# A change to a kernel

A Trainium2 kernel in raw Bass. Each change is traced through the code before it is run; then its result is given, and at the end why.

## The inputs

From the reference program:

~~~python
kernel_name = 'mk_xattn_ffn_d1_seqx_r4_10a197'
~~~

The reference program's inputs, by name, type and shape:

~~~text
x: float32 [16, 112, 256]
ctx_1024: float32 [16, 375, 256]
L0_xattn_w_sim: float32 [768]
L0_xattn_b_sim: float32 [1]
L0_xattn_W_qv: float32 [1024, 256]
L0_xattn_b_qv: float32 [256]
L0_ffn_ln1_w: float32 [4, 256]
L0_ffn_ln2_w: float32 [4, 256]
L0_ffn_wq: float32 [4, 256, 1024]
L0_ffn_wk: float32 [4, 256, 256]
L0_ffn_wv: float32 [4, 256, 256]
L0_ffn_wo: float32 [4, 1024, 256]
L0_ffn_wr: float32 [4, 256, 8]
L0_ffn_wg: float32 [4, 8, 256, 512]
L0_ffn_wu: float32 [4, 8, 256, 512]
L0_ffn_wd: float32 [4, 8, 512, 256]
~~~

## The kernel

This version passes the check below. Parts that the changes do not touch are left out, as marked.

~~~python
from contextlib import ExitStack
import concourse.bass as bass
from concourse import mybir
ALU = mybir.AluOpType
ACT = mybir.ActivationFunctionType
AX_X = mybir.AxisListType.X
F32 = mybir.dt.float32
BF16 = mybir.dt.bfloat16
U32 = mybir.dt.uint32
I32 = mybir.dt.int32
B, S, D = 16, 112, 256
CTX = 375
CR = 125
CB = CTX // CR
L, NH, NKV, HD = 4, 16, 4, 64
FF, E, TOPK = 512, 8, 2
KD = D // 128
GB = 4
GN = GB * S
# ... lines 20 to 24 left out
SLOT = 128
DECS = 5
PARTS = ((0, 9), (9, 16))
PN = max(z - a for a, z in PARTS)
WHOLE = -(-(PARTS[0][1] * S * TOPK - E * (SLOT - 1)) // SLOT)
NT = B * S * TOPK // SLOT + E - 1
# ... lines 31 to 36 left out
assert NT % 2 == 1 and WHOLE % 2 == 0
# ... lines 38 to 42 left out
C_ID, C_H = 0, 128
# ... lines 44 to 59 left out
def constants():
# ... lines 61 to 76 left out
    c[:, C_G:C_G + E] = SLOT * (WHOLE + np.arange(E))
# ... lines 78 to 84 left out
    return c
class Steps:
    def __init__(self, engine, sem, base):
        self.engine, self.sem, self.base, self.n = engine, sem, base, 0
    def __call__(self, instruction):
        self.n += 1
        instruction.then_inc(self.sem, 1)
        self.engine.wait_ge(self.sem, self.base + self.n)
def xattn_ffn(nc, x, ctx_1024, w_sim, b_sim, W_qv, b_qv, ln1_w, ln2_w, wq, wk, wv, wo, wr, wg, wu, wd, const, out):
    with ExitStack() as stack:
        def sb(name, shape, dt=F32):
            return stack.enter_context(nc.sbuf_tensor(name, shape, dt))
        def sem(name):
            return stack.enter_context(nc.semaphore(name))
# ... lines 99 to 104 stand in the diff
        wd_s = arena[:, 16384:24576]
        at = [0]
        def part(width, p=128):
            at[0] += width
            assert at[0] <= 24576
            return arena[0:p, at[0] - width:at[0]]
        dec = [part(CB * D, CR).rearrange("p (c d) -> p c d", c=CB) for _ in range(DECS)]
        decT = part(KD * CTX).rearrange("p (k j) -> p k j", k=KD)
        enc = part(B * D, S).rearrange("p (b d) -> p b d", b=B)
        encT = part(8 * KD * S).rearrange("p (b k i) -> p b k i", b=8, k=KD)
        hqT = part(4 * KD * S).rearrange("p (b k i) -> p b k i", b=4, k=KD)
        ehT = part(4 * KD * S).rearrange("p (b k i) -> p b k i", b=4, k=KD)
        e3T = part(KD * S).rearrange("p (k i) -> p k i", k=KD)
        attn = [part(CTX + 1, S) for _ in range(2)]
# ... lines 119 to 137 left out
        QKW = KD * (NH + NKV) * HD
        qk = sb("qk", [128, QKW + 10 * TN])
        q_flat = [qk[:, c * QKW:c * QKW + 8 * TN] for c in range(2)]
        qT = [q.rearrange("p (n t) -> p n t", n=8) for q in q_flat]
        k_flat = [qk[:, c * QKW + 8 * TN:c * QKW + 10 * TN] for c in range(2)]
        keys = [k.rearrange("p (x t) -> p x t", x=2) for k in k_flat]
        raw = qk[:, 0:KD * (NH + NKV) * HD].rearrange("p (k n) -> p k n", k=KD)
        xe = [sb(f"xe{u}", [128, D])[:, :] for u in range(2)]
        res_l = qk[0:S, 0:B * D].rearrange("p (b d) -> p b d", b=B)
        v_s = sb("v_s", [S, GB, NKV * HD])
        parena = sb("parena", [128, NH * S])
        prob = parena[0:S, :].rearrange("q (n k) -> q n k", n=NH)
        tarena = sb("tarena", [128, NKV * GN])
        probT = tarena[0:S, :].rearrange("k (n t) -> k n t", n=NKV)
# ... lines 152 to 161 stand in the diff
        cst = sb("cst", [128, C_END])
        ident = cst[:, C_ID:C_ID + 128]
        rows_b = sb("rows_b", [128, 2, S], BF16)
        causal_b = sb("causal_b", [128, 2, S], BF16)
        low_b = sb("low_b", [S, S], BF16)
        ones_b = sb("ones_b", [S, S], BF16)
        ln1T = sb("ln1T", [128, L + 1, KD])
        ln2T = sb("ln2T", [128, L, KD])
        wr_s = sb("wr_s", [128, L, KD, E])
        wsT = sb("wsT", [128, 3, KD])
        bsim = sb("bsim", [S, 1])
        lg = sb("lg", [S, 2, E])
        top = sb("top", [S, B, 8])
        idx = sb("idx", [S, B, 8], U32)
# ... lines 176 to 193 left out
        tef = sb("tef", [1, NK - WHOLE, 2 * E])
        tes = sb("tes", [1, NK - WHOLE])
        tew = sb("tew", [1, NK - WHOLE])
# ... lines 197 to 199 left out
        rsum = sb("rsum", [S, 2, NH])
        rrec = sb("rrec", [S, NH])
        gate = sb("gate", [S, 2, PN])
        er = sb("er", [128, 2, 2])
        g_tmp = sb("g_tmp", [S, GB + PN])
        ms1, r1 = sb("ms1", [S, GB]), sb("r1", [S, GB])
        ms2, r2 = sb("ms2", [S, B]), sb("r2", [S, PN])
        xsq = sb("xsq", [S, 2, D], BF16)
        ps = stack.enter_context(nc.psum_tensor("ps", [128, 8, 512], F32))
        ld_const, ld_const2, ld_xw, ld_ln = sem("ld_const"), sem("ld_const2"), sem("ld_xw"), sem("ld_ln")
        ld_dec = [sem(f"ld_dec{i}") for i in range(DECS)]
        ld_x = [sem(f"ld_x{i}") for i in range(4)]
        ld_wq = sem("ld_wq")
        ld_wo, ld_wv, ld_mw, ld_raw, aw_ready = (sem(n) for n in ("ld_wo", "ld_wv", "ld_mw", "ld_raw", "aw_ready"))
# ... lines 214 to 219 stand in the diff
        scattered = [sem(f"scattered{i}") for i in range(2)]
        c_bf, z_ready = sem("c_bf"), sem("z_ready")
        enc_ready, xT_done, decT_ready, encT_ready, e3_ready = (sem(n) for n in ("enc_ready", "xT_done", "decT_ready", "encT_ready", "e3_ready"))
        sim_done, max_ready, exp_done, rec_ready, attn_ready, aT_done, aT_ready, hq_done, hq_ready = (sem(n) for n in (
            "sim_done", "max_ready", "exp_done", "rec_ready", "attn_ready", "aT_done", "aT_ready", "hq_done", "hq_ready"))
        bt_top, bt_exp, bt_row, bt_col, hc_ready, wm_ready = (sem(n) for n in (
            "bt_top", "bt_exp", "bt_row", "bt_col", "hc_ready", "wm_ready"))
        eh_ready, xb_ready, p_done, r_ready, x_ready = (sem(n) for n in ("eh_ready", "xb_ready", "p_done", "r_ready", "x_ready"))
        p_v, p_qk, p_sc, p_pt, p_ot, p_wo, p_t2, p_lg, p_t1, p_rt = (sem(n) for n in (
            "p_v", "p_qk", "p_sc", "p_pt", "p_ot", "p_wo", "p_t2", "p_lg", "p_t1", "p_rt"))
        a_v, a_exp, a_pt, a_ot, a_sq1, a_xn1, a_t1, a_sq2, a_t2, a_rt = (sem(n) for n in (
            "a_v", "a_exp", "a_pt", "a_ot", "a_sq1", "a_xn1", "a_t1", "a_sq2", "a_t2", "a_rt"))
        d_rope, d_max, d_norm, d_wo, d_lg, d_x, d_yr, d_oh, d_rt, d_pos, d_te, d_out, d_gate = (sem(n) for n in (
# ... lines 233 to 239 stand in the diff
        ZP = 112
        zero = tarena[0:ZP, 0:5 * DX].rearrange("p (r d) -> p r d", r=5)
        rows = ZP * 5
        ZERO_STORES = HROWS // rows
        assert HROWS % rows == 0
        block = stack.enter_context(nc.Block())
        def bc(ap, axis, shape):
            return ap.unsqueeze(axis).to_broadcast(shape)
        def alone(engine):
            engine.sem_inc(passed, 1)
        def score_bank(b, p):
            return 2 * p if b else 2 - 2 * p
        def heads(b, p):
            n = score_bank(b, p)
            return ps[0:S, n:n + 2, 0:GN].rearrange("q n (h k) -> q n h k", k=S)
        @block.sync
        def _(sp):
# ... lines 257 to 279 left out
            sp.dma_start(ln1T[:, L, :], ln1_w[0].rearrange("(p k) -> p k", k=KD)).then_inc(ld_ln, 16)
            sp.dma_start(ln2T[:, :, :], ln2_w.rearrange("l (p k) -> p l k", k=KD)).then_inc(ld_ln, 16)
            sp.dma_start(wr_s[:, :, :, :], wr.rearrange("l (p k) e -> p l k e", k=KD)).then_inc(ld_ln, 16)
            def layer_of(a, l):
                return a[l] if isinstance(l, int) else a[bass.ds(l, 1)].rearrange("a r c -> (a r) c")
            def raw_weights(l):
                for w, c0, c1 in ((wq, 0, NH * HD), (wk, NH * HD, (NH + NKV) * HD)):
                    sp.dma_start(raw[:, :, c0:c1], layer_of(w, l).rearrange("(p k) n -> p k n", k=KD)).then_inc(ld_raw, 16)
            def value_weights(l):
                sp.dma_start(wv_s[:, :, :], layer_of(wv, l).rearrange("(p k) n -> p k n", k=KD)).then_inc(ld_wv, 16)
            def out_weights(l, piece):
                j, p = piece // 2, piece % 2
                quarter = layer_of(wo, l).rearrange("(p j i d) n -> j d p i n", p=2, j=2, i=4)[j]
                sp.dma_start(wo_s[64 * j:64 * j + 64, 4 * p:4 * p + 4, :], quarter[:, p]).then_inc(ld_wo, 16)
# ... lines 294 to 304 stand in the diff
            load_dec(7)
            load_dec(8)
            value_weights(0)
            for piece in range(4):
                load_dec(9 + piece)
                out_weights(0, piece)
            for b in range(13, B):
                load_dec(b)
            sp.wait_ge(st_zero, ZERO_STORES * 16)
            for u in range(2):
                sp.dma_start(sorted_y[u:u + 1, :], zero[u:u + 1, 0, 0:D]).then_inc(st_ye[u], 16)
            sp.wait_ge(r_ready, B)
            sp.dma_start(res_d, res).then_inc(st_res, 16)
            sp.wait_ge(x_ready, B)
            def layer_io(l, last):
# ... lines 320 to 325 left out
                def load_tile(T, u, peeled=False):
                    if not peeled:
                        sp.wait_ge(m_r, l * NT + T - 1)
                        alone(sp)
                    for c in range(4):
                        src = sorted_x[bass.ds((NT - 1) * SLOT - T * SLOT, SLOT), 64 * c:64 * c + 64]
                        sp.dma_start(xe[u][32 * c:32 * c + 32, :].rearrange("j (r x) -> j r x", r=4),
                                     src.rearrange("(r j) x -> j r x", r=4)).then_inc(ld_xe[u], 16)
                def load_factors(T, u, peeled=False):
                    if not peeled:
                        sp.wait_ge(m_h, l * NT + T - 1)
                        alone(sp)
                    sp.dma_start(er[:, u, :], sorted_x[bass.ds((NT - 1) * SLOT - T * SLOT, SLOT), D + 1:D + 3]).then_inc(ld_er[u], 16)
                def store_tile(T, u):
                    sp.wait_ge(m_y, l * NT + T + 1)
                    sp.dma_start(sorted_y[bass.ds(T * SLOT, SLOT), :], ye[u]).then_inc(st_ye[u], 16)
# ... lines 342 to 372 left out
                for i in range(2, WHOLE // 2 - 1):
                    pair(i)
                sp.wait_ge(scattered[1], (l + 1) * 16 * (B - PARTS[0][1]) * TOPK)
                alone(sp)
                with sp.Fori(WHOLE // 2 - 1, NT // 2 - 1) as i:
# ... lines 378 to 392 left out
        def _(pool):
            pool.memset(tarena[:, :], 0.0).then_inc(z_ready, 1)
# ... lines 395 to 399 left out
            assert ZERO_FROM >= 0
            eps = Steps(pool, g_eps, 0)
            def norm_factors(out, var, at=0):
                width = var.shape[-1]
                alone(pool)
# ... lines 405 to 420 left out
            def arrange_weights(n):
                pool.wait_ge(ld_raw, n * 16 * 2)
                alone(pool)
                for k in range(KD):
                    for h in range(2):
                        for a in range(2):
                            for p in range(2):
                                src = raw[:, k, 0:NH * HD].rearrange("x (p j i h a d) -> x p h a i j d", p=2, j=2, i=4, h=2, a=2)[:, p, h, a]
                                dst = wqk_s[:, k, 2 + 4 * p:6 + 4 * p, :].rearrange("x i (j a h d) -> x h a i j d", j=2, a=2, h=2)[:, h, a]
                                pool.tensor_copy(dst, src)
                            src = raw[:, k, NH * HD:(NH + NKV) * HD].rearrange("x (p j h a d) -> x h a p j d", p=2, j=2, h=2, a=2)[:, h, a]
                            dst = wqk_s[:, k, 0:2, :].rearrange("x p (j a h d) -> x h a p j d", j=2, a=2, h=2)[:, h, a]
                            last = pool.tensor_copy(dst, src)
                last.then_inc(aw_ready, 1)
            def gather(l, b):
                if b >= 2:
                    pool.wait_ge(d_yr, l * B + b - 1)
                alone(pool)
                for k in range(TOPK):
                    pool.indirect_dma_start(
                        out=y_in[:, b % 2, k, :], out_offset=None,
                        in_=sorted_y[0:FIRST * SLOT, :] if b < PARTS[0][1] else sorted_y,
                        in_offset=bass.IndirectOffsetOnAxis(ap=pos[:, b, k:k + 1], axis=0)).then_inc(gathered[b % 2], 16)
# ... lines 444 to 477 left out
            def scatter(h, b):
                for k in range(TOPK):
                    pool.indirect_dma_start(
                        out=sorted_x if h == 0 else sorted_x[0:HROWS - WHOLE * SLOT, :],
                        out_offset=bass.IndirectOffsetOnAxis(ap=pos_x[:, b, k:k + 1], axis=0),
                        in_=x_sb[:, b, :], in_offset=None).then_inc(scattered[h], 16)
            def scatter_first(l, a, z):
                if a == 0:
                    pool.wait_ge(d_pos, l * 2 + 1)
                    alone(pool)
                for b in range(a, z):
                    scatter(0, b)
            def move_rows(l):
# ... lines 491 to 493 left out
                alone(pool)
# ... lines 495 to 507 left out
            for i in range(-4, B + 4):
# ... lines 509 to 524 left out
                if ZERO_FROM <= i < B:
                    n = i - ZERO_FROM
                    pool.dma_start(sorted_x[rows * n:rows * n + rows, :].rearrange("(r p) d -> p r d", p=ZP), zero).then_inc(st_zero, 16)
# ... lines 528 to 540 left out
            for b in range(PARTS[0][1], B):
                i = b - PARTS[0][1]
                for k in range(TOPK):
                    pool.indirect_dma_start(
                        out=y_late[i][:, k, :], out_offset=None, in_=sorted_y,
                        in_offset=bass.IndirectOffsetOnAxis(ap=pos[:, b, k:k + 1], axis=0)).then_inc(late[i], 16)
        @block.tensor
        def _(pe):
            pe.wait_ge(ld_const, 16)
            def turn(b):
                pe.wait_ge(ld_dec[b % DECS], (b // DECS + 1) * 16)
                for k in range(KD):
                    for c in range(CB):
                        last = pe.transpose(ps[:, k, c * CR:c * CR + CR],
                                            dec[b % DECS][:, c, :].rearrange("p (m k) -> p k m", k=KD)[:, k], ident[0:CR, 0:CR])
                    last.then_inc(xT_done, 1)
                pe.wait_ge(enc_ready, b + 1)
                for k in range(KD):
                    last = pe.transpose(ps[:, 2, k * S:k * S + S],
                                        enc[:, b, :].rearrange("p (m k) -> p k m", k=KD)[:, k], ident[0:S, 0:S])
# ... lines 561 to 569 left out
            def batt_rows(m):
                pe.wait_ge(max_ready, 4 * m + 4)
                return pe.transpose(ps[0:2, 4, BT_ROW:BT_ROW + S], simmax[:, 2 * m:2 * m + 2], ident[0:S, 0:S])
            def batt_columns(m):
# ... lines 574 to 576 left out
                return pe.transpose(ps[0:S, 4, BT_COL:BT_COL + 2], batt_row, ident[0:2, 0:2])
# ... lines 578 to 585 left out
            def turn_attn(b):
                pe.wait_ge(attn_ready, b + 1)
                for c in range(CB):
                    last = pe.transpose(ps[0:CR, 4, c * S:c * S + S], attn[b % 2][:, c * CR:c * CR + CR], ident[0:S, 0:S])
# ... lines 590 to 616 left out
            def norm_turn(l, g, k, bank, at):
                if k == 0:
                    pe.wait_ge(a_xn1, l * B + 2 * g + 2)
                for u in range(2):
                    last = pe.transpose(ps[:, bank, at + u * S:at + u * S + S],
                                        xn1[:, u, :].rearrange("p (m k) -> p k m", k=KD)[:, k], ident[0:S, 0:S])
# ... lines 623 to 654 left out
            def layer(l, last_layer):
                def turn_probs(b, unit):
# ... lines 657 to 661 left out
                    for i in range(4):
                        last = pe.transpose(ps[0:S, 4 + j, i * S:i * S + S], prob[:, p * 8 + j * 4 + i, :], ident[0:S, 0:S])
# ... lines 664 to 675 left out
                def turn_x(b):
                    pe.wait_ge(d_wo, l * B + b + 1)
                    for k in range(KD):
                        last = pe.transpose(ps[:, 7, k * S:k * S + S],
                                            x_sb[:, b, 0:D].rearrange("p (m k) -> p k m", k=KD)[:, k], ident[0:S, 0:S])
# ... lines 681 to 687 left out
                def out_project(b, p):
                    pe.wait_ge(a_ot, l * 32 + 2 * b + p + 1)
                    for i in range(4):
                        last = pe.matmul(ps[0:S, 6, 0:D], oT[:, p, i * S:i * S + S], wo_s[:, 4 * p + i, :],
                                         start=(p == 0 and i == 0), stop=(p == 1 and i == 3))
                    if p:
                        last.then_inc(p_wo, 1)
                def count_rows(h, bank):
                    pe.wait_ge(d_oh, l * 2 + h + 1)
                    N = (PARTS[h][1] - PARTS[h][0]) * TOPK
                    out_w = (N + 1) * E
                    hot = oh_b[h][:, :, :].rearrange("p a e -> p (a e)")
                    pe.matmul(ps[0:S, bank, RANKS:RANKS + out_w], ones_b[:, :], hot[:, 0:out_w], start=True, stop=False)
                    for n in range(2, N + 1):
                        pe.matmul(ps[0:S, bank, RANKS + n * E:RANKS + out_w], ones_b[:, :], hot[:, E:E + out_w - n * E],
                                  start=False, stop=False)
                    pe.matmul(ps[0:S, bank, RANKS:RANKS + out_w], low_b[:, :], hot[:, E:E + out_w], start=False, stop=True).then_inc(p_rt, 1)
                wr_l = wr_s[:, bass.ds(l, 1), :, :].rearrange("p a k e -> p (a k) e")
                def up(T, u, e, w, bank, done):
                    for k in range(KD):
# ... lines 708 to 727 stand in the diff
                    return pe.value_load(tile_e[0:1, bass.ds(T, 1)], min_val=0, max_val=E - 1)
                def early_turns(T):
                    n = l + 1
                    if T == AHEAD + 3:
                        pe.wait_ge(d_rt, l * 2 + 2)
                        for k in range(KD):
                            norm_turn(n, 0, k, 7, k * TN)
                    if T == AHEAD + 7:
                        norm_turn(n, 1, 0, 5, 256)
                    if T == AHEAD + 8:
                        pe.wait_ge(a_t1, n * B + 3)
                        norm_turn(n, 1, 1, 5, 256)
                def early_heads(T):
                    n, m = l + 1, T - AHEAD - 3
# ... lines 742 to 748 left out
                def iteration(b):
                    g, odd = b // 2, b % 2
                    more = g + 1 < NP
                    if b:
# ... lines 753 to 766 left out
                        if b == B - 1:
                            pe.wait_ge(ld_mw, (l + 1) * 16 * 3 * E)
                            pe.wait_ge(d_te, l * 2 + 1)
                            e0, e1 = expert_of(0), expert_of(1)
# ... lines 771 to 776 left out
                    else:
# ... lines 778 to 780 left out
                        elif more:
                            heads_of(l, g + 1, 2, 0)
                        else:
                            pe.wait_ge(m_xT, l * NT + 1)
                            up(0, 0, e0, wg_s, 0, m_g)
# ... lines 786 to 794 left out
                    elif odd:
                        up(0, 0, e0, wu_s, 1, m_u)
# ... lines 797 to 803 left out
                    else:
                        pe.wait_ge(a_exp, l * 32 + 2 * b + 2)
                        if odd:
                            pe.wait_ge(m_xT, l * NT + 2)
                            up(1, 1, e1, wg_s, 2, m_g)
                    if b == RANK_STEP:
                        count_rows(0, 3)
                    if b == 0:
                        pe.wait_ge(moe_done, l + 1)
                    if not odd:
                        pe.wait_ge(a_v, l * NP + g + 1)
                    if odd and g + 2 < NP:
                        pe.wait_ge(a_pt, l * 64 + b * 4 + 3)
                        for k in range(KD):
                            norm_turn(l, g + 2, k, 4, k * TN)
                    weigh(b)
                def tile(T, u, n, first=False, early=False, end=False, count=False):
                    e = expert_of(T)
                    if not first:
# ... lines 823 to 829 stand in the diff
                    if early:
                        early_turns(T)
                    up(T, u, e, wu_s, 2 * u + 1, m_u)
                    if first:
                        turn_x(B - 1)
# ... lines 835 to 842 stand in the diff
                    tile(i * 2, 0, i + 1)
# ... lines 844 to 850 stand in the diff
                tile(2, 0, 2, count=True)
                tile(3, 1, 3)
                for i in range(2, WHOLE // 2):
                    pair(i)
                pe.wait_ge(d_te, l * 2 + 2)
                alone(pe)
                with pe.Fori(WHOLE // 2, AHEAD // 2) as i:
# ... lines 858 to 867 stand in the diff
                if i >= 3:
                    project(i - 3, 0)
                if i >= 0:
                    if i % 2 == 0:
                        if i:
                            contexts(i // 2 - 1)
                        batt_rows(i // 2)
                    else:
                        batt_columns(i // 2)
                    turn_attn(i)
                if i + 2 < B:
                    turn(i + 2)
                if i >= 3:
# ... lines 881 to 911 left out
        def _(act):
# ... lines 913 to 926 left out
            def normalise(b, out):
                act.wait_ge(factors_ready[out], b + 1)
                src, dst, done = (res[:, b, :], x_sb[:, b, 0:D], x_ready) if out else (x_sb[:, b, 0:D], enc[:, b, :], enc_ready)
                act.activation(dst, src, ACT.Identity, bias=shift[out][:, b:b + 1], scale=rstd[out][:, b:b + 1]).then_inc(done, 1)
# ... lines 931 to 966 left out
            def copy_in(l, g, k, bank, at, turned=2):
                act.wait_ge(p_t1, l * B + 2 * g + turned)
                if not isinstance(l, int):
                    alone(act)
                scale = ln1T[:, l, k:k + 1] if isinstance(l, int) else ln1T[:, bass.ds(l, 1), k]
# ... lines 972 to 984 left out
            def layer(l, last_layer):
# ... lines 986 to 988 left out
                def copy_outputs(b, p):
                    act.wait_ge(p_ot, l * 32 + 2 * b + p + 1)
                    act.activation(oT[:, p, :], ps[:, 6 + p, 0:GN], ACT.Copy).then_inc(a_ot, 1)
# ... lines 992 to 997 left out
                def copy_out(b):
                    act.wait_ge(p_t2, l * B + b + 1)
                    alone(act)
                    for k in range(KD):
                        last = act.activation(x2T[:, k, :], ps[:, 7, k * S:k * S + S], ACT.Copy,
                                              scale=ln2T[:, bass.ds(l, 1), k])
                    last.then_inc(a_t2, 1)
                def gate_exponents(h):
                    act.wait_ge(d_gate, l * 2 + h + 1)
                    n = PARTS[h][1] - PARTS[h][0]
                    act.activation(gate[:, 1, 0:n], gate[:, 0, 0:n], ACT.Exp).then_inc(a_rt, 1)
                def scale_tile(T, u):
                    act.wait_ge(m_r, l * NT + T + 1)
                    alone(act)
                    for k in range(KD):
                        last = act.activation(xeT[u][:, k, :], xeT[u][:, k, :], ACT.Copy, scale=ln2T[:, bass.ds(l, 1), k])
                    last.then_inc(m_xT, 1)
                def tanh(T, u, n):
                    act.wait_ge(m_g, l * NT + T + 1)
                    act.wait_ge(ld_er[u], l * 16 * TILES[u] + n * 16)
                    if not (isinstance(T, int) and T == 0):
# ... lines 1019 to 1028 stand in the diff
                        copy_outputs(b - 1, 0)
                        copy_outputs(b - 1, 1)
                    if not odd and 0 < g < NP - 1:
                        for k in range(KD):
                            copy_in(l, g + 1, k, 4, k * TN)
                    if b + LEAD - 1 < B:
                        square_in(l, b + LEAD - 1)
                    if b:
                        exponents(l, b, 0)
                        exponents(l, b, 1)
                    else:
                        for u in range(2):
                            act.wait_ge(st_ye[u], l * 16 * TILES[u] + 16)
                    if not odd:
# ... lines 1043 to 1060 left out
                def early(T, place):
                    n, at = l + 1, T - AHEAD
# ... lines 1063 to 1071 left out
                        if at == 2:
                            norm_in(n, 0)
                        if at == 3:
                            square_in(n, 2)
                        if at == 4:
                            square_in(n, 3)
                        if at == 5:
                            norm_in(n, 1)
                        if at == 7:
                            copy_in(n, 1, 0, 5, 256, 1)
                        if at == 8:
                            copy_in(n, 1, 1, 5, 256)
                def tile(T, u, n, first=False, ahead=False, end=False):
                    tanh(T, u, n)
# ... lines 1086 to 1099 stand in the diff
                copy_outputs(B - 1, 1)
                copy_hidden(0)
                tile(1, 1, 1, first=True)
# ... lines 1103 to 1109 stand in the diff
                    tile(T, T % 2, T // 2 + 1, ahead=not last_layer, end=(T == NT - 1))
                if not last_layer:
                    exponents(l + 1, 0, 0, 0, 2)
                copy_hidden(NT - 1)
                if not last_layer:
                    exponents(l + 1, 0, 0, 2, 8)
                    exponents(l + 1, 0, 1)
            act.dma_start(dec[0], ctx_1024[0].rearrange("(c p) d -> p c d", p=CR)).then_inc(ld_dec[0], 16)
            for i in range(-4, B):
                if i >= 1:
                    copy_hq(i - 1)
                if i >= 1 and i % 2:
                    batt_exponents(i // 2)
                if 0 <= i + 3 < B:
# ... lines 1124 to 1126 left out
                if i >= 0:
# ... lines 1128 to 1130 left out
                    elif i:
# ... lines 1132 to 1170 left out
        def _(dve):
            step = Steps(dve, dx, 0)
            def spread_of(src, b, out):
                if b:
                    dve.wait_ge(var_ready[out], b)
                alone(dve)
                step(dve.bn_stats(stats[out], src))
                alone(dve)
# ... lines 1179 to 1232 left out
            def combine(step, l, b):
                rows = [y_in[:, b % 2, k, :] for k in range(TOPK)]
                if l == L and b >= PARTS[0][1]:
                    dve.wait_ge(late[b - PARTS[0][1]], 16 * TOPK)
                    rows = [y_late[b - PARTS[0][1]][:, k, :] for k in range(TOPK)]
# ... lines 1238 to 1240 left out
                step(dve.scalar_tensor_tensor(out=row, in0=rows[0], scalar=wts[:, b, 0:1], in1=row, op0=ALU.mult, op1=ALU.add))
                dve.scalar_tensor_tensor(out=row, in0=rows[1], scalar=wts[:, b, 1:2], in1=row,
# ... lines 1243 to 1247 left out
            def rotate(step, l, g, m, bank, between=None):
# ... lines 1249 to 1252 left out
                if m == 0 and not (isinstance(l, int) and l == 0 and g == 0):
# ... lines 1254 to 1258 left out
                alone(dve)
                dve.stream_shuffle(rope[m % 2][:, :], ps[:, bank, 0:GN], [(i + 16) % 32 for i in range(32)]).then_inc(step.sem, 1)
                step.n += 1
                dve.tensor_tensor(tokens(out_c), tokens(ps[:, bank, 0:GN]), bc(cst[:, C_COS:C_COS + S], 1, [128, GB, S]), ALU.mult)
                dve.wait_ge(step.sem, step.base + step.n)
                ins = dve.tensor_tensor(tokens(rope[m % 2][:, :]), tokens(rope[m % 2][:, :]),
                                        bc(cst[:, C_SIN:C_SIN + S], 1, [128, GB, S]), ALU.mult)
                if m == 0:
                    if between and g > 1:
                        ins.then_inc(step.sem, 1)
                        step.n += 1
                        between(2 * g - 3)
                        dve.wait_ge(step.sem, step.base + step.n)
# ... lines 1272 to 1280 left out
            def layer(l, last_layer):
# ... lines 1282 to 1295 left out
                def top_two(b):
                    dve.wait_ge(d_lg, l * B + b + 1)
                    alone(dve)
                    step(dve.max(top[:, b, :], lg[:, b % 2, :]))
                    alone(dve)
# ... lines 1301 to 1335 left out
                def starts_of_first():
# ... lines 1337 to 1339 left out
                    fit = tef[:, 0:WHOLE, 0:E]
                    step(dve.tensor_tensor(fit, bc(ends[0:1, 0, :], 1, [1, WHOLE, E]),
                                           bc(cst[0:1, C_T:C_T + WHOLE], 2, [1, WHOLE, E]), ALU.is_le))
                    step(dve.tensor_reduce(tes[:, 0:WHOLE], fit, AX_X, ALU.add))
                    dve.tensor_copy(tile_e[:, 0:WHOLE], tes[:, 0:WHOLE]).then_inc(d_te, 1)
# ... lines 1345 to 1350 left out
                def place_first(part):
# ... lines 1352 to 1362 left out
                    step(dve.tensor_scalar(far, rank, float(WHOLE * SLOT), float(E * SLOT), ALU.is_ge, ALU.mult))
# ... lines 1364 to 1387 left out
                def experts_of_later():
                    T = NK - WHOLE
                    step(dve.tensor_tensor(tef[:, :, :], bc(ends[0:1, :, :].rearrange("p a e -> p (a e)"), 1, [1, T, 2 * E]),
                                           bc(cst[0:1, C_T + WHOLE:C_T + NK], 2, [1, T, 2 * E]), ALU.is_le))
# ... lines 1392 to 1394 left out
                    dve.tensor_scalar(tile_e[:, WHOLE + E:NT], tes[:, :], float(E - 1), None, ALU.min).then_inc(d_te, 1)
# ... lines 1396 to 1406 left out
                def turn_tile(T, u, n):
                    dve.wait_ge(ld_xe[u], l * 64 * TILES[u] + n * 64)
                    if not (isinstance(T, int) and T < 2):
                        dve.wait_ge(m_u, l * NT + T - 1)
                    alone(dve)
                    dve.transpose(xeT[u][:, :, :].rearrange("p k (r j) -> p k r j", r=4),
                                  xe[u].rearrange("p (r i k) -> p k r i", r=4, k=KD)).then_inc(m_r, 1)
# ... lines 1414 to 1460 left out
                        turn_tile(0, 0, 1)
                        turn_tile(1, 1, 1)
                    if l == 0 and b == 0:
                        dve.wait_ge(x_ready, B)
                        dve.sem_inc(d_x, B - LEAD)
                        dve.sem_inc(d_yr, B - LEAD)
                    if b == RANK_STEP:
                        copy_ranks(0, 3)
                        tiles_of_first()
                    if b == RANK_STEP + 1:
                        place_first(0)
                def hidden(T, u):
                    inner = Steps(dve, dm, l * NT + T)
# ... lines 1474 to 1481 stand in the diff
                    dve.tensor_copy(ye[u], ps[:, 6, u * D:u * D + D]).then_inc(m_y, 1)
                def finish(b):
                    combine(step, L, b)
                    step(dve.tensor_scalar(x_sb[:, b, 0:D], x_sb[:, b, 0:D], CLIP, -CLIP, ALU.min, ALU.max))
                    if b % GB == 0:
                        dve.wait_ge(ld_res, 16 * (b // GB + 1))
                    dve.tensor_tensor(x_sb[:, b, 0:D], x_sb[:, b, 0:D], res_l[:, b, :], ALU.add).then_inc(d_out, 1)
                def early(T):
                    n, at = l + 1, T - AHEAD
                    if 3 <= at < 3 + LOADS:
                        rotate(step, n, 0, at - 3, 7)
                    if at < LEAD:
# ... lines 1494 to 1499 stand in the diff
                        take_logits(B - 1)
                        top_two(B - 1)
                        choose(1)
# ... lines 1503 to 1509 stand in the diff
                hidden(0, 0)
                turn_tile(2, 0, 2)
                add_attention(B - 1)
                tile(1, 1, 1, first=True)
                factors(1)
                tile(2, 0, 1, count=True)
                place_second()
                tile(3, 1, 2)
                tile(4, 0, 2)
                experts_of_later()
                tile(5, 1, 3)
                gates(1)
                alone(dve)
                with dve.Fori(3, AHEAD // 2) as i:
                    pair(i)
                for T in range(AHEAD, NT - 1):
                    tile(T, T % 2, T // 2 + T % 2)
                    if last_layer and T > AHEAD:
                        finish(T - AHEAD - 1)
# ... lines 1529 to 1534 stand in the diff
                if not last_layer:
                    maxima(step, l + 1, 0, 1)
                copy_result(NT - 1, 0, NT // 2 + 1)
                if last_layer:
                    for b in range(NT - 2 - AHEAD, B):
                        finish(b)
                else:
                    dve.wait_ge(m_y, (l + 1) * NT)
                    dve.sem_inc(moe_done, 1)
                    assert step.n == (DVE_LAYER if l else DVE_FIRST), step.n
            def startup():
                dve.wait_ge(ld_const2, 16)
                dve.wait_ge(z_ready, 4)
                dve.tensor_copy(tile_e[:, WHOLE:WHOLE + E], cst[0:1, C_E:C_E + E])
# ... lines 1549 to 1583 left out
            mix_weights(B - 2)
            maxima(turns, 0, 0, 0)
            mix_weights(B - 1)
            add_rows(B - 2)
            maxima(turns, 0, 0, 1)
            add_rows(B - 1)
            dve.sem_inc(moe_done, 1)
            assert turns.n == DVE_LEAD
            for l in range(L):
                layer(l, l == L - 1)
RANKS = 256
OUT_PIECES = ((0, 4), (4, 8), (8, 12), (12, 14), (14, 15), (15, 16))
BT_ROW, BT_COL, BT_HC = 3 * S, 4 * S, 4 * S + 2
X_PIECES = ((0, 1), (1, 4), (4, 8), (8, B))
# ... lines 1598 to 1603 stand in the diff
        "L0_ffn_wd"]
def kernel(**inputs):
    import numpy as _np
    import concourse.bacc as _bacc
    from concourse import mybir as _mybir
    from concourse.bass_utils import run_bass_kernel_spmd as _run
    nc = _bacc.Bacc("TRN2", target_bir_lowering=False, num_devices=1)
    arrays, args = {}, []
    given = {name: _np.ascontiguousarray(inputs[name]) for name in _INS}
    given["constants"] = constants()
    for name, a in given.items():
        arrays[f"in_{name}_dram"] = a
        args.append(nc.dram_tensor(f"in_{name}_dram", a.shape, _mybir.dt.from_np(a.dtype), kind="ExternalInput").ap())
    args.append(nc.dram_tensor("out_0_dram", (B, S, D), _mybir.dt.float32, kind="ExternalOutput").ap())
# ... lines 1618 to 1620 left out
~~~

## The check

Each version is built for the chip and then run in the instruction-level simulator with its race detector on. The run must end, and the outputs must be finite and agree with the reference within bounds. A version can fail by a data race, a semaphore race, a deadlock, NaN or inf, wrong values, a read of memory that it has not written, or a refusal by the build. The simulator fills memory that was never written with NaN and refuses most reads of bytes that still belong to an earlier tile. The race detector takes semaphore waits and drains, with what follows from them, as order. Queue order serves between TensorE's matmuls and transposes, except in the row-tile case below; on another engine it does not order a compute instruction's write after an earlier compute instruction's read, whatever the distance. It also counts as data races, when nothing orders them, two engines on one PSUM bank and 32-partition quadrant, reads included; two matmuls from different row tiles of one tiling mode into one bank and quadrant; and two Pool instructions in which different Q7 cores both read or both write the same 16 partitions, the cores being counted from each operand's start partition. A wait on an engine's compute instruction covers its earlier compute instructions. Most reads of SBUF or PSUM bytes last written under another tensor's name are refused, padding included.

## Change 1, to the kernel above

~~~diff
--- before.py
+++ after.py
@@ -99,6 +99,7 @@
         sorted_x = nc.dram_tensor("sorted_x", [HROWS, DX], F32, kind="Internal").ap()
         sorted_y = nc.dram_tensor("sorted_y", [HROWS, D], F32, kind="Internal").ap()
         res_d = nc.dram_tensor("res_d", [S, B, D], F32, kind="Internal").ap()
+        hid_d = [nc.dram_tensor(f"hid_d{u}", [2, 128, 4, 64], F32, kind="Internal").ap() for u in range(2)]
         arena = sb("arena", [128, 3 * E * KD * FF])
         wg_s = arena[:, 0:8192]
         wu_s = arena[:, 8192:16384]
@@ -152,10 +153,12 @@
         y_late = [arena[0:S, i * TOPK * D:(i + 1) * TOPK * D].rearrange("p (k d) -> p k d", k=TOPK) for i in range(B - PARTS[0][1])]
         xeT = [sb(f"xeT{u}", [128, KD, SLOT]) for u in range(2)]
         th = parena[:, 1024:1536]
-        hid = [parena[:, 512:1024], tarena[:, 0:512]]
-        hidT = tarena[:, 512:1024].rearrange("p (c t) -> p c t", c=4)
+        hid = parena[:, 512:1024]
+        hidB = [tarena[:, 0:512], parena[:, 0:512]]
         ye = [tarena[:, 1024 + 256 * u:1280 + 256 * u] for u in range(2)]
         oT = sb("oT", [128, 2, GN])
+        hidG = [tarena[:, 512:1024], oT[:, :, :].rearrange("p a n -> p (a n)")[:, 0:512]]
+        hidT = hidG[0].rearrange("p (c t) -> p c t", c=4)
         rope = [sb(f"rope{i}", [128, GN]) for i in range(2)]
         xn1 = sb("xn1", [S, 2, D])
         x2T = sb("x2T", [128, KD, S])
@@ -214,6 +217,8 @@
         ld_xe = [sem(f"ld_xe{i}") for i in range(2)]
         ld_er = [sem(f"ld_er{i}") for i in range(2)]
         st_ye = [sem(f"st_ye{i}") for i in range(2)]
+        st_hid = [sem(f"st_hid{i}") for i in range(2)]
+        ld_hid = [sem(f"ld_hid{i}") for i in range(2)]
         st_res, st_zero, st_out, ld_res = sem("st_res"), sem("st_zero"), sem("st_out"), sem("ld_res")
         gathered = [sem(f"gathered{i}") for i in range(2)]
         late = [sem(f"late{b}") for b in range(PARTS[0][1], B)]
@@ -233,7 +238,7 @@
             "d_rope", "d_max", "d_norm", "d_wo", "d_lg", "d_x", "d_yr", "d_oh", "d_rt", "d_pos", "d_te", "d_out", "d_gate"))
         m_g, m_u, m_th, m_dn, moe_done = (sem(n) for n in ("m_g", "m_u", "m_th", "m_dn", "moe_done"))
         m_xT, m_tanh, m_hT = (sem(n) for n in ("m_xT", "m_tanh", "m_hT"))
-        m_r, m_h, m_y = (sem(n) for n in ("m_r", "m_h", "m_y"))
+        m_r, m_h, m_y, m_z = (sem(n) for n in ("m_r", "m_h", "m_y", "m_z"))
         dv, dm, dx, passed = sem("dv"), sem("dm"), sem("dx"), sem("passed")
         g_eps, g_r1, g_r2, g_rope = (sem(n) for n in ("g_eps", "g_r1", "g_r2", "g_rope"))
         var_ready, factors_ready = ([sem(f"{n}{i}") for i in ("e", "o")] for n in ("var", "factors"))
@@ -294,11 +299,11 @@
             def expert_weights(l):
                 for e in range(E):
                     sp.wait_ge(p_wo, l * B + e + 1)
-                    for w, s, k in ((wg, wg_s, KD), (wu, wu_s, KD), (wd, wd_s, 4)):
-                        src = w[l] if isinstance(l, int) else w[bass.ds(l, 1)].rearrange("a e r c -> (a e) r c")
-                        src = src.rearrange("e (p k) n -> p e k n", k=k)
-                        sp.dma_start(s[:, 1024 * e:1024 * e + 1024].rearrange("p (k n) -> p k n", k=k),
-                                     src[:, e]).then_inc(ld_mw, 16)
+                    for w, s in ((wg, wg_s), (wu, wu_s)):
+                        sp.dma_start(s[:, 1024 * e:1024 * e + 1024].rearrange("p (k n) -> p k n", k=KD),
+                                     w[l].rearrange("e (p k) n -> p e k n", k=KD)[:, e]).then_inc(ld_mw, 16)
+                    sp.dma_start(wd_s[:, 1024 * e:1024 * e + 1024].rearrange("p (h x) -> p h x", h=2),
+                                 wd[l].rearrange("e (h p w) n -> p e h (w n)", h=2, w=2)[:, e]).then_inc(ld_mw, 16)
             load_dec(5)
             load_dec(6)
             raw_weights(0)
@@ -708,20 +713,27 @@
                         last = pe.matmul(ps[:, bank, :], xeT[u][:, k, :], w[:, bass.ds(e * 1024 + k * 512, 512)],
                                          start=(k == 0), stop=(k == KD - 1))
                     last.then_inc(done, 1)
-                def turn_hidden(T, u):
+                def turn_hidden(T):
+                    n = l * (EARLY + 1) + min(T, EARLY)
                     pe.wait_ge(m_h, l * NT + T + 1)
-                    if not (isinstance(T, int) and T == 0):
-                        pe.wait_ge(m_hT, l * NT + T)
+                    if T:
+                        pe.wait_ge(m_hT, n)
                     for c in range(4):
                         last = pe.transpose(ps[:, 4, c * SLOT:c * SLOT + SLOT],
-                                            hid[u].rearrange("p (m c) -> p c m", c=4)[:, c], ident)
+                                            hid.rearrange("p (h m w) -> p h w m", h=2, w=2)[:, c // 2, c % 2], ident)
                     last.then_inc(m_th, 1)
-                def down(T, u, e):
-                    pe.wait_ge(m_hT, l * NT + T + 1)
+                def down(T, u, n, e):
+                    if n is None:
+                        pe.wait_ge(m_hT, l * (EARLY + 1) + min(T, EARLY) + 1)
+                        rows = hidT
+                    else:
+                        pe.wait_ge(ld_hid[u], l * HID * 16 + n * 16)
+                        rows = hidG[u].rearrange("p (h t w) -> p h w t", h=2, w=2)
                     if not (isinstance(T, int) and T == 0):
                         pe.wait_ge(m_y, l * NT + T)
                     for c in range(4):
-                        last = pe.matmul(ps[:, 6, u * D:u * D + D], hidT[:, c, :], wd_s[:, bass.ds(e * 1024 + c * D, D)],
+                        chunk = rows[:, c, :] if n is None else rows[:, c // 2, c % 2, :]
+                        last = pe.matmul(ps[:, 6, u * D:u * D + D], chunk, wd_s[:, bass.ds(e * 1024 + c * D, D)],
                                          start=(c == 0), stop=(c == 3))
                     last.then_inc(m_dn, 1)
                 def expert_of(T):
@@ -823,7 +835,8 @@
                         pe.wait_ge(m_xT, l * NT + T + 1)
                         pe.wait_ge(m_h, l * NT + T - 1)
                         up(T, u, e, wg_s, 2 * u, m_g)
-                        turn_hidden(T - 1, 1 - u)
+                        if isinstance(T, int) and T <= EARLY:
+                            turn_hidden(T - 1)
                     if count:
                         pe.wait_ge(d_lg, (l + 1) * B)
                         count_rows(1, 7)
@@ -835,8 +848,12 @@
                     if early:
                         early_heads(T)
                     if early and end:
+                        pe.wait_ge(m_h, l * NT + NT - 1)
                         scores(l + 1, 0, 0)
-                    down(T - 1, 1 - u, expert_of(T - 1))
+                    if isinstance(T, int) and T <= EARLY:
+                        down(T - 1, 1 - u, None, expert_of(T - 1))
+                    elif not (isinstance(T, int) and T == EARLY + 1):
+                        down(T - 2, u, n - 1 - u - EARLY // 2, expert_of(T - 2))
                     if first:
                         route_logits(B - 1)
                 def pair(i):
@@ -844,7 +861,7 @@
                     tile(i * 2 + 1, 1, i + 2)
                 for b in range(B):
                     iteration(b)
-                turn_hidden(0, 0)
+                turn_hidden(0)
                 for p in range(2):
                     out_project(B - 1, p)
                 tile(1, 1, 2, first=True)
@@ -858,10 +875,11 @@
                     pair(i)
                 for T in range(AHEAD, NT):
                     tile(T, T % 2, (T + 1) // 2 + 1, early=not last_layer, end=(T == NT - 1))
-                turn_hidden(NT - 1, 0)
+                down(NT - 2, 1, HID, expert_of(NT - 2))
+                turn_hidden(NT - 1)
                 if not last_layer:
                     scores(l + 1, 0, 1)
-                down(NT - 1, 0, expert_of(NT - 1))
+                down(NT - 1, 0, None, expert_of(NT - 1))
             for i in range(-2, B):
                 if i + 1 >= 0 and i + 1 < B:
                     similar(i + 1)
@@ -1019,10 +1037,29 @@
                         act.wait_ge(m_h, l * NT + T)
                     act.activation(th, ps[:, 2 * u, :], ACT.Tanh, scale=er[:, u, 0:1]).then_inc(m_tanh, 1)
                 def copy_hidden(T):
-                    act.wait_ge(m_th, l * NT + T + 1)
-                    if not (isinstance(T, int) and T == 0):
-                        act.wait_ge(m_dn, l * NT + T)
+                    act.wait_ge(m_th, l * (EARLY + 1) + min(T, EARLY) + 1)
+                    if T:
+                        act.wait_ge(m_dn, l * NT + (T if T < EARLY else T - 1))
                     act.activation(hidT, ps[:, 4, :].rearrange("p (c t) -> p c t", c=4), ACT.Copy).then_inc(m_hT, 1)
+                def store_hidden(T, u, n):
+                    act.wait_ge(m_z, l * 2 * HID + T - EARLY + 1)
+                    alone(act)
+                    if not (isinstance(T, int) and T < EARLY + 2):
+                        act.wait_ge(ld_hid[u], l * HID * 16 + n * 16)
+                        alone(act)
+                    for r in range(4):
+                        act.dma_start(hid_d[u][:, :, r, :].rearrange("h (c i) x -> i (h c) x", c=4),
+                                      hidB[u][32 * r:32 * r + 32, :].rearrange("i (g x) -> i g x", g=8)).then_inc(st_hid[u], 16)
+                def load_hidden(T, u, n):
+                    act.wait_ge(st_hid[u], l * HID * 64 + n * 64 + 64)
+                    alone(act)
+                    if isinstance(T, int) and T < EARLY + 2:
+                        act.wait_ge(m_dn, l * NT + EARLY)
+                    else:
+                        act.wait_ge(m_dn, l * NT + T - 1)
+                    alone(act)
+                    act.dma_start(hidG[u].rearrange("p (h x) -> p h x", h=2),
+                                  hid_d[u].rearrange("h p r x -> p h (r x)")).then_inc(ld_hid[u], 16)
                 def iteration(b):
                     g, odd = b // 2, b % 2
                     if b:
@@ -1086,14 +1123,18 @@
                     if first:
                         copy_out(B - 1)
                         square_out(B - 1)
+                    elif isinstance(T, int) and T <= EARLY:
+                        copy_hidden(T - 1)
                     else:
-                        copy_hidden(T - 1)
+                        load_hidden(T - 1, 1 - u, n - 2 + u - EARLY // 2)
                     if ahead:
                         early(T, 0)
                     if not end:
                         scale_tile(T + 1, 1 - u)
                     if ahead:
                         early(T, 1)
+                    if not (isinstance(T, int) and (T < EARLY or end)):
+                        store_hidden(T, u, n - 1 - EARLY // 2)
                 for b in range(B):
                     iteration(b)
                 copy_outputs(B - 1, 0)
@@ -1103,7 +1144,9 @@
                 tile(2, 0, 2)
                 tile(3, 1, 2)
                 gate_exponents(1)
-                with act.Fori(2, AHEAD // 2) as i:
+                for T in range(4, EARLY + 2):
+                    tile(T, T % 2, T // 2 + 1)
+                with act.Fori(EARLY // 2 + 1, AHEAD // 2) as i:
                     tile(i * 2, 0, i + 1)
                     tile(i * 2 + 1, 1, i + 1)
                 for T in range(AHEAD, NT):
@@ -1474,8 +1517,14 @@
                     dve.wait_ge(m_tanh, l * NT + T + 1)
                     inner(dve.scalar_tensor_tensor(out=th, in0=th, scalar=1.0, in1=ps[:, 2 * u, :], op0=ALU.add, op1=ALU.mult))
                     dve.wait_ge(m_u, l * NT + T + 1)
-                    dve.scalar_tensor_tensor(out=hid[u], in0=th, scalar=er[:, u, 1:2], in1=ps[:, 2 * u + 1, :],
+                    dve.scalar_tensor_tensor(out=hid, in0=th, scalar=er[:, u, 1:2], in1=ps[:, 2 * u + 1, :],
                                              op0=ALU.mult, op1=ALU.mult).then_inc(m_h, 1)
+                def blocks(T, u, n):
+                    dve.wait_ge(m_h, l * NT + T + 1)
+                    if not (isinstance(T, int) and T < EARLY + 2):
+                        dve.wait_ge(st_hid[u], l * HID * 64 + n * 64)
+                    dve.transpose(hidB[u].rearrange("p (g j w) -> p g w j", g=8, w=2),
+                                  hid.rearrange("p (g i w) -> p g w i", g=8, w=2)).then_inc(m_z, 1)
                 def copy_result(T, u, n):
                     dve.wait_ge(m_dn, l * NT + T + 1)
                     dve.wait_ge(st_ye[u], l * 16 * TILES[u] + n * 16)
@@ -1494,6 +1543,8 @@
                         rows_in(step, n, at)
                 def tile(T, u, n, first=False, count=False):
                     hidden(T, u)
+                    if not (isinstance(T, int) and T < EARLY):
+                        blocks(T, u, n - u - EARLY // 2)
                     if not (isinstance(T, int) and T + 2 >= NT):
                         turn_tile(T + 2, u, n - u + 2)
                     if first:
@@ -1503,7 +1554,10 @@
                     if count:
                         copy_ranks(1, 7)
                         tiles_of_second()
-                    copy_result(T - 1, 1 - u, n)
+                    if isinstance(T, int) and T <= EARLY:
+                        copy_result(T - 1, 1 - u, n)
+                    elif not (isinstance(T, int) and T == EARLY + 1):
+                        copy_result(T - 2, u, n - u)
                 def pair(i):
                     tile(i * 2, 0, i)
                     tile(i * 2 + 1, 1, i + 1)
@@ -1529,6 +1583,7 @@
                     if not last_layer:
                         early(T)
                 hidden(NT - 1, 0)
+                copy_result(NT - 3, 0, NT // 2)
                 if not last_layer:
                     maxima(step, l + 1, 0, 0)
                 copy_result(NT - 2, 1, NT // 2)
@@ -1598,6 +1653,9 @@
 HEAD_STEP = B - LOADS
 RANK_STEP = PARTS[0][1] + 1
 AHEAD = NT - 9
+EARLY = 4
+HID = (NT - 1 - EARLY) // 2
+assert EARLY % 2 == 0 and EARLY + 2 <= WHOLE
 assert AHEAD > FIRST and AHEAD % 2 == 0
 _INS = ["x", "ctx_1024", "L0_xattn_w_sim", "L0_xattn_b_sim", "L0_xattn_W_qv", "L0_xattn_b_qv", "L0_ffn_ln1_w",
         "L0_ffn_ln2_w", "L0_ffn_wq", "L0_ffn_wk", "L0_ffn_wv", "L0_ffn_wo", "L0_ffn_wr", "L0_ffn_wg", "L0_ffn_wu",
~~~

### Trace

Step 1. Hunks in order.
- `hid_d[u]`: DRAM [2,128,4,64] F32, two of them.
- `hid` becomes single, parena 512:1024. `hidB` is tarena 0:512 and parena 0:512. `hidG` is tarena 512:1024 and the first 512 columns of `oT`. `hidT` is a view of `hidG[0]`.
- New semaphores: `st_hid` x2, `ld_hid` x2, `m_z`.
- `expert_weights`: `wd_s` gets a new row order.
- PE: `down` (bank 6) gets a direct form and a DRAM form, and `turn_hidden` (bank 4) stays for the direct form. `down` lags two tiles in the DRAM form, and there is an `m_h` wait before `scores`.
- ACT: `copy_hidden` counts, `store_hidden`, `load_hidden`, and tiles 4 and 5 peeled.
- DVE: `blocks`, and `copy_result` lagging by two.
- `EARLY`, `HID`.

Step 2. Constants. NT = 3584/128 + 7 = 35. WHOLE = ceil(1000/128) = 8, AHEAD = 26, EARLY = 4, HID = (35-1-4)/2 = 15. DRAM-form tiles are 4..33: 15 even and 15 odd. Direct tiles are 0..3 and 34, five per layer, which is EARLY+1. The assert 6 <= 8 holds.

Step 3. Do the weights and the direct turn agree? `wd` row h*256+2p+w lands at `wd_s` column h*512+w*256+n, which is c*D with c = 2h+w. `turn_hidden` takes column h*256+2m+w for chunk c and puts m on partitions. They agree. (w n) merges, since the w stride is 256. `w[l]` needs an integer l. The call of `expert_weights` is left out. The visible DVE loop and the `last_layer` branches use Python integers.

Step 4. Does the DRAM path permute correctly? The DVE transposes 32x32 blocks: `hidB[32r+i, 64g+2j+w] = hid[32r+j, 64g+2i+w]`. The store for r puts this at h = g//4, row 32c+i, x = 2j+w. The h stride 32768 equals four c strides of 8192, so (h c) merges. The load gives `hidG[m, 256h+64r+2j+w]`, and `p (h t w)` reads t = 32r+j. The feature is 256h+64c+2i+w = 256h+2m+w, the same as the weights. Each [h, m, r, x] is written by the four stores, so nothing is read unwritten. Dims are at most four, the transpose is F32 to F32 in SBUF, and partition starts are multiples of 32.

Step 5. Is single `hid` overwritten too soon? Tile T's write waits for `m_u` T+1. In PE tile T the `up(... wu_s ...)` follows `turn_hidden(T-1)` for T up to 4, and for T = 1 `turn_hidden(0)` precedes the tile. That covers PE reads. The `blocks(T-1)` read is on DVE, where queue order does not serve. However, `inner(...)` in `hidden(T)` increments and waits on an instruction after `blocks(T-1)`, which covers it. ACT's `m_z` wait before `tanh(T)` gives the same order. Closed twice.

Step 6. `m_z`, `st_hid` and store indices, layer 0. DVE tile(4,0,2) calls blocks n = 0; tile(5,1,3) n = 0; tile 6 with n = 3 gives 1 and waits for `st_hid[0]` 64. ACT tile(4,0,3) stores n = 0 after `m_z` 1. Tile 5 stores n = 0 after 2. Tile 6 (n=4) stores n = 1 after `m_z` 3 and `ld_hid[0]` 16. The last is tile 33, n = 17 on ACT, index 14, `m_z` 30. Each layer adds 30 to `m_z`, 960 to each `st_hid` and 240 to each `ld_hid`, matching the bases.

Step 7. Loads. ACT tile(5,1,3) loads (4,0,0), waiting for `st_hid[0]` 64, all four stores. Tile(6,0,4) loads (5,1,0). Tile 34 (n=18) loads (33,1,14), waiting for 960. The destination: loads 4 and 5 wait for `m_dn` 4, so `down(3)` has left `hidT`, and earlier `out_project` reads of `oT` are finished. Load 6 waits for `m_dn` 5, so `down(4)` is done. Load 33 waits for 32, so `down(31)` is done. All are full counts, as the Trainium skill's DMA page requires for landed data.

Step 8. PE indices. Tile 6 has n = 4, so down(4,0,1). Tile 7 has n = 5, u = 1, so down(5,1,1). Tile 33: n = 18, down(31,1,14). Tile 34: down(32,0,15). Then `down(33,1,HID)`, `turn_hidden(34)` and `down(34)`. Downs run 0..34 without a gap, since tile 5 issues none. Bank 6: each after `down(0)` waits for `m_y` of the previous `copy_result`.

Step 9. DVE results. Tile 2i calls copy_result(2i-2,0,i), and tile 2i+1 calls (2i-1,1,i). The old counts were t/2+1 for even and (t+1)/2 for odd, which these equal. The tail is 32 with 17, 33 with 17, 34 with 18. That is complete.

Step 10. Direct counts. `turn_hidden(34)` waits for `m_hT` 5l+4. `copy_hidden(34)` waits for `m_th` 5l+5 and `m_dn` 33, so `down(32)` has finished with `hidG[0]`. Bank 4 stays between PE and ACT in order.

Step 11. Removed waits. The old turn gave `m_h` T in every tile. Banks 2u and 2u+1 need only hidden(T-2), given by `m_h` T-1. `scores(l+1,0,0)` writes banks 2 and 3, read by hidden(33), and the added wait for 34 supplies that. `scores(l+1,0,1)` on banks 0 and 1 follows `turn_hidden(34)`. Could `early_heads` have leaned on it for bank 7? The old value covered hidden(T-1), not DVE `early(T-1)` after it, so it never supplied that order. The waits themselves are left out.

Step 12. Does `exponents(l+1,0,0,0,2)` overwrite `hidB[1]` under a DMA? It writes `prob`, possibly parena columns below 512, after ACT tile 34. That tile's load waited for `st_hid[1]` 960 of the layer, so the store has finished reading. Heads from column 512 up follow `copy_hidden(34)`, hence the PE turn. Next layer's `probT` follows similarly, and `oT` is rewritten only after `p_ot`, later on PE than `down(33)`.

Step 13. Is there a cycle? ACT tile T needs load T-1 after store T-1, issued at its previous tile's end, and `down(T-3)` in PE tile T-1, whose load was issued in ACT tile T-2. Store T needs hidden(T), hence PE `up`, before PE's `down(T-2)`. At the tail, copy 32, down 33, copy 33, down 34 advance in turn.

Step 14. SP's tile loads and stores are unchanged while `m_y` comes a tile later. `store_tile(k)` now needs DVE tile k+2, whose turn needs `load_tile(k+4)`. That load is possible after turn(k+2) in DVE tile k, before the old copy of k in tile k+1, so an order following readiness has it first. `scattered[1]` is awaited just before i = 3, consistent with the first load there being tile 8 = 2i+2. With store 2i-2 this is exactly k+4. The order inside `pair` is left out, so this stays open.

Step 15. Weighing. No printed line gives a fault. The riskiest new access is the `hidG[1]` load into `oT`, closed by `act.wait_ge(m_dn, l * NT + EARLY)`. The remaining exposure is a hang through the unseen SP order. The forecast is a pass.

Verdict before the run: it passes the check (chance of passing: 77 in 100).

### Result

The version passed the check. It also gave the right result on a Trainium2 chip.

## Why change 1 passed

A near version produced NaN or inf:

~~~text
NonfiniteError: hid_d1 has 65536 nan elements, 100%
~~~

From that version to this one:

~~~diff
--- before.py
+++ after.py
@@ -1145,5 +1145,7 @@
                 tile(3, 1, 2)
                 gate_exponents(1)
-                with act.Fori(2, AHEAD // 2) as i:
+                for T in range(4, EARLY + 2):
+                    tile(T, T % 2, T // 2 + 1)
+                with act.Fori(EARLY // 2 + 1, AHEAD // 2) as i:
                     tile(i * 2, 0, i + 1)
                     tile(i * 2 + 1, 1, i + 1)
~~~

The weak point is where ACT passes from the direct form to the DRAM form. `tile` picks `copy_hidden(T - 1)` only under `isinstance(T, int) and T <= EARLY`, so a loop register always takes `load_hidden(T - 1, 1 - u, n - 2 + u - EARLY // 2)`.

In the near version `act.Fori(2, AHEAD // 2)` starts at tile 4 with u = 0 and n = 3. Its call is therefore a load of tile 3 with u = 1 and index 3 - 2 + 0 - 2 = -1. The wait on `st_hid[1]` becomes l·960 - 64 + 64, which is 0 in layer 0 and holds at once. Nothing has been stored in `hid_d[1]` then, since its first store belongs to tile 5. The message fits: `hid_d1` has 2·128·4·64 = 65536 elements, 100% NaN. The same branch also leaves out `copy_hidden(3)`, for which `down(3)` waits; a hang there is likely but not run.

The line `for T in range(4, EARLY + 2)` makes tiles 4 and 5 Python integers. Tile 4 then copies directly. Tile 5 loads tile 4 with index 0 after `st_hid[0]` reaches 64, and the `Fori` starts at tile 6, which loads tile 5 with index 0 after `st_hid[1]` reaches 64. The deciding rule comes from the code; that unwritten memory is NaN comes from the check.

The trace in hindsight. Steps 6 and 7 carry the pass: they recount the store and load indices of tiles 4, 5 and 6 with the peeled calls and find every load behind its four stores. The trace noted the peel in step 1 but did not ask what a register T would choose in tile 4, the fault the near version shows; step 15 named the `oT` load as riskiest instead. The result settles step 14's open doubt, which rested on the left-out SP order inside `pair`: there was no hang in the simulator or on the chip. It also settles step 3's integer l for `w[l]` and step 11's left-out waits, as far as these runs go.

To carry over. When a change picks between two paths by `isinstance(T, int)` and a tile number, check that every tile meant for the special path is unrolled, and compute the first loop trip's index: a negative one can turn its semaphore wait into one that holds at once, as index -1 did here with a wait for 0 in layer 0.
